# Stage A: layer normalisation moved from VectorE to ScalarE and the rotary sum moved from VectorE to GpSimd

A Trainium2 kernel in raw Bass, reviewed for correctness before it was run.

## The reference

~~~python
import numpy as np
import jax
import jax.numpy as jnp
def _softmax(x, axis=-1):
    return jax.nn.softmax(x, axis=axis)
def _gelu(x):
    return jax.nn.gelu(x, approximate=True)
def _silu(x):
    return jax.nn.silu(x)
def _sigmoid(x):
    return jax.nn.sigmoid(x)
def _layernorm(x, axis=-1, eps=1e-05):
    m = jnp.mean(x, axis=axis, keepdims=True)
    v = jnp.var(x, axis=axis, keepdims=True)
    return (x - m) / jnp.sqrt(v + eps)
def _scatter_add(tgt, idx, src, axis=0):
    return tgt.at[idx].add(src)
def _segment_sum(src, seg, n):
    return jax.ops.segment_sum(src, seg, n)
kernel_name = 'mk_prb_d1_jaxref_r4_92c536'
def setup_inputs(seed: int=0):
    np.random.seed(seed)
    _w = jnp.asarray
    def _L0_attn_setup():
        import jax, jax.numpy as jnp
        import numpy as np
        EMBED_DIM = 256
        NUM_HEADS = 16
        HEAD_DIM = EMBED_DIM // NUM_HEADS
        ROPE_BASE = 10000.0
        def rotate_half(x):
            d = x.shape[-1] // 2
            x1, x2 = (x[..., :d], x[..., d:])
            return jnp.concatenate((-x2, x1), axis=-1)
        key = jax.random.key(seed)
        k_x, k_wqkv, k_bqkv, k_wo, k_bo = jax.random.split(key, 5)
        C = EMBED_DIM
        x = jax.random.normal(k_x, (4, 512, C), dtype=jnp.float32)
        s = 1.0 / np.sqrt(C)
        W_qkv = jax.random.uniform(k_wqkv, (C, 3 * C), minval=-s, maxval=s, dtype=jnp.float32)
        b_qkv = jax.random.uniform(k_bqkv, (3 * C,), minval=-s, maxval=s, dtype=jnp.float32)
        W_out = jax.random.uniform(k_wo, (C, C), minval=-s, maxval=s, dtype=jnp.float32)
        b_out = jax.random.uniform(k_bo, (C,), minval=-s, maxval=s, dtype=jnp.float32)
        return {'x': x, 'W_qkv': W_qkv, 'b_qkv': b_qkv, 'W_out': W_out, 'b_out': b_out}
    _L0_attn_in = _L0_attn_setup()
    def _L0_ffn_setup():
        import jax, jax.numpy as jnp
        import numpy as np
        B, S, H = (2, 256, 256)
        E, F = (16, 128)
        G, TOPK_G, TOPK = (4, 2, 4)
        N_SHARED = 2
        ROUTE_SCALE = 1.0
        FS = N_SHARED * F
        def _gate(x, w_gate):
            T = x.shape[0]
            scores = jax.nn.sigmoid(x @ w_gate.T)
            sv = scores.reshape(T, G, E // G)
            group_scores = jax.lax.top_k(sv, 2)[0].sum(-1)
            top_groups = jax.lax.top_k(group_scores, TOPK_G)[1]
            allowed = jnp.zeros((T, G), dtype=bool).at[jnp.arange(T)[:, None], top_groups].set(True)
            masked = jnp.where(allowed[:, :, None], sv, -jnp.inf).reshape(T, E)
            _, idx = jax.lax.top_k(masked, TOPK)
            w = jnp.take_along_axis(scores, idx, axis=1)
            w = w / (w.sum(-1, keepdims=True) + 1e-06) * ROUTE_SCALE
            return (w, idx)
        def _swiglu(x, w1, w3, w2):
            return jax.nn.silu(x @ w1.T) * (x @ w3.T) @ w2.T
        key = jax.random.key(seed)
        ks = jax.random.split(key, 8)
        scale = 0.02
        return {'hidden_states': jax.random.normal(ks[0], (B, S, H), dtype=jnp.float32), 'w_gate': jax.random.normal(ks[1], (E, H), dtype=jnp.float32) * scale, 'w1_e': jax.random.normal(ks[2], (E, F, H), dtype=jnp.float32) * scale, 'w3_e': jax.random.normal(ks[3], (E, F, H), dtype=jnp.float32) * scale, 'w2_e': jax.random.normal(ks[4], (E, H, F), dtype=jnp.float32) * scale, 'w1_s': jax.random.normal(ks[5], (FS, H), dtype=jnp.float32) * scale, 'w3_s': jax.random.normal(ks[6], (FS, H), dtype=jnp.float32) * scale, 'w2_s': jax.random.normal(ks[7], (H, FS), dtype=jnp.float32) * scale}
    _L0_ffn_in = _L0_ffn_setup()
    _d = {'L0_attn_x': _L0_attn_in['x'], 'L0_attn_W_qkv': _L0_attn_in['W_qkv'], 'L0_attn_b_qkv': _L0_attn_in['b_qkv'], 'L0_attn_W_out': _L0_attn_in['W_out'], 'L0_attn_b_out': _L0_attn_in['b_out'], 'L0_ffn_w_gate': _L0_ffn_in['w_gate'], 'L0_ffn_w1_e': _L0_ffn_in['w1_e'], 'L0_ffn_w3_e': _L0_ffn_in['w3_e'], 'L0_ffn_w2_e': _L0_ffn_in['w2_e'], 'L0_ffn_w1_s': _L0_ffn_in['w1_s'], 'L0_ffn_w3_s': _L0_ffn_in['w3_s'], 'L0_ffn_w2_s': _L0_ffn_in['w2_s']}
    _x0 = _d['L0_attn_x']
    _d['L0_attn_x'] = jax.random.normal(jax.random.fold_in(jax.random.key(seed), 1), (4, 1024, 256), dtype=_x0.dtype)
    del _x0
    return _d
def reference(L0_attn_x, L0_attn_W_qkv, L0_attn_b_qkv, L0_attn_W_out, L0_attn_b_out, L0_ffn_w_gate, L0_ffn_w1_e, L0_ffn_w3_e, L0_ffn_w2_e, L0_ffn_w1_s, L0_ffn_w3_s, L0_ffn_w2_s):
    def _L0_attn_ref(x, W_qkv, b_qkv, W_out, b_out):
        import jax, jax.numpy as jnp
        import numpy as np
        EMBED_DIM = 256
        NUM_HEADS = 16
        HEAD_DIM = EMBED_DIM // NUM_HEADS
        ROPE_BASE = 10000.0
        def rotate_half(x):
            d = x.shape[-1] // 2
            x1, x2 = (x[..., :d], x[..., d:])
            return jnp.concatenate((-x2, x1), axis=-1)
        B, T, C = x.shape
        H, Dh = (NUM_HEADS, HEAD_DIM)
        qkv = (x @ W_qkv + b_qkv).reshape(B, T, 3, H, Dh).transpose(2, 0, 3, 1, 4)
        q, k, v = (qkv[0], qkv[1], qkv[2])
        inv_freq = 1.0 / ROPE_BASE ** (jnp.arange(0, Dh, 2, dtype=jnp.float32) / Dh)
        freqs = jnp.arange(T, dtype=jnp.float32)[:, None] * inv_freq[None, :]
        emb = jnp.concatenate((freqs, freqs), axis=-1)
        cos, sin = (jnp.cos(emb), jnp.sin(emb))
        q = q * cos + rotate_half(q) * sin
        k = k * cos + rotate_half(k) * sin
        scale = 1.0 / np.sqrt(Dh)
        attn = jax.nn.softmax(jnp.einsum('bhqd,bhkd->bhqk', q, k) * scale, axis=-1)
        out = jnp.einsum('bhqk,bhkd->bhqd', attn, v)
        out = out.transpose(0, 2, 1, 3).reshape(B, T, C)
        return out @ W_out + b_out
    def _L0_ffn_ref(hidden_states, w_gate, w1_e, w3_e, w2_e, w1_s, w3_s, w2_s):
        import jax, jax.numpy as jnp
        import numpy as np
        B, S, H = (2, 256, 256)
        E, F = (16, 128)
        G, TOPK_G, TOPK = (4, 2, 4)
        N_SHARED = 2
        ROUTE_SCALE = 1.0
        FS = N_SHARED * F
        def _gate(x, w_gate):
            T = x.shape[0]
            scores = jax.nn.sigmoid(x @ w_gate.T)
            sv = scores.reshape(T, G, E // G)
            group_scores = jax.lax.top_k(sv, 2)[0].sum(-1)
            top_groups = jax.lax.top_k(group_scores, TOPK_G)[1]
            allowed = jnp.zeros((T, G), dtype=bool).at[jnp.arange(T)[:, None], top_groups].set(True)
            masked = jnp.where(allowed[:, :, None], sv, -jnp.inf).reshape(T, E)
            _, idx = jax.lax.top_k(masked, TOPK)
            w = jnp.take_along_axis(scores, idx, axis=1)
            w = w / (w.sum(-1, keepdims=True) + 1e-06) * ROUTE_SCALE
            return (w, idx)
        def _swiglu(x, w1, w3, w2):
            return jax.nn.silu(x @ w1.T) * (x @ w3.T) @ w2.T
        shape = hidden_states.shape
        x = hidden_states.reshape(-1, H)
        weights, idx = _gate(x, w_gate)
        combine = (jax.nn.one_hot(idx, E, dtype=x.dtype) * weights[..., None]).sum(1)
        g = jax.nn.silu(jnp.einsum('th,efh->tef', x, w1_e))
        u = jnp.einsum('th,efh->tef', x, w3_e)
        routed = jnp.einsum('tef,ehf,te->th', g * u, w2_e, combine)
        shared = _swiglu(x, w1_s, w3_s, w2_s)
        return (routed + shared).reshape(shape)
    x = L0_attn_x
    xn = _layernorm(x, axis=-1)
    x = x + _L0_attn_ref(xn, L0_attn_W_qkv, L0_attn_b_qkv, L0_attn_W_out, L0_attn_b_out) + _L0_ffn_ref(xn, L0_ffn_w_gate, L0_ffn_w1_e, L0_ffn_w3_e, L0_ffn_w2_e, L0_ffn_w1_s, L0_ffn_w3_s, L0_ffn_w2_s)
    return x
_drawn_inputs = setup_inputs
def setup_inputs(seed=0):
    import zlib
    import numpy as np
    out = dict(_drawn_inputs(seed))
    spreads = {}
    factors = {'L0_attn_W_qkv': 5.048,
     'L0_ffn_w_gate': 8.0,
     'L0_ffn_w1_e': 8.0,
     'L0_ffn_w3_e': 8.0,
     'L0_ffn_w2_e': 8.0,
     'L0_ffn_w1_s': 3.383,
     'L0_ffn_w3_s': 3.348,
     'L0_ffn_w2_s': 3.351,
     'L0_attn_b_qkv': 3.683,
     'L0_attn_b_out': 7.065}
    for name, (base, spread) in spreads.items():
        noise = np.random.default_rng([zlib.crc32(name.encode()), seed]).standard_normal(out[name].shape)
        drawn = base * np.exp(spread * noise) if base else spread * noise
        out[name] = jnp.asarray(drawn.astype(out[name].dtype))
    for name, factor in factors.items():
        out[name] = (out[name] * factor).astype(out[name].dtype)
    return out
~~~

## The kernel before

This version passed the check below.

Parts that the change does not touch are left out, as marked.

~~~python
from contextlib import ExitStack
import numpy as np
import concourse.bass as bass
from concourse import mybir
F32 = mybir.dt.float32
BF16 = mybir.dt.bfloat16
F32R = mybir.dt.float32r
I32, U32 = mybir.dt.int32, mybir.dt.uint32
ALU = mybir.AluOpType
ACT = mybir.ActivationFunctionType
AX = mybir.AxisListType
P = 128
B, T, C = 4, 1024, 256
N = B * T
H, D = 16, 16
NT = N // P
TPB = T // P
CC = C // P
E, F = 16, 128
NS = 2
G, TOPG, TOPK = 4, 2, 4
NX = N * TOPK // P + E
RW = C + 1
EPS = 1e-5
ROPE_BASE = 10000.0
HG = 4
NG = B * H // HG
GR = HG * D
QH = T // 2
VW = D + 1
PARTS = 2
Q_PART = [0, 0, 1]
K_PART = [0, 1, 0]
TERMS = len(Q_PART)
KR = TERMS * D
MR = PARTS
LANE = 64
SCALE = D ** -0.5
def need(eng, sem, n):
    if isinstance(n, int) and n <= 0:
        return
    eng.wait_ge(sem, n)
def wait_alone(eng, sem, n, passed):
    eng.wait_ge(sem, n)
    eng.sem_inc(passed, 1)
class Chain:
    def __init__(self, eng, sem, passed=None):
# ... lines 48 to 61 left out
def rounds(eng, n, emit):
    emit(0)
    with eng.Fori(1, n) as j:
        emit(j)
def steps(eng, n, per, total, work):
    deepest = max(lag for lag, _ in work)
    def round_(j, count=per):
        for s in range(count):
            for lag, part in work:
                k = j * per + s - lag
                if isinstance(k, int) and not 0 <= k < total:
                    continue
                part(k, (s - lag) % per, j + (s - lag) // per)
# ... lines 75 to 78 left out
def stage_a(nc, x, w_qkvg, b_qkv, rope, s_q, s_k, s_v, s_xn, keep, first):
    W = 3 * C + E
    with ExitStack() as ctx:
        sb = lambda n, s, d=F32: ctx.enter_context(nc.sbuf_tensor(n, s, d))
        ps = lambda n, s: ctx.enter_context(nc.psum_tensor(n, s, F32))
        sem = lambda n: ctx.enter_context(nc.semaphore(n))
        xs = sb("xs", [P, NT, C])
        wsb = sb("wsb", [P, CC, W])
        brow = sb("brow", [1, W])
        brest = sb("brest", [1, W])
        bparts = [sb(f"bpart{n}", [1, W], BF16) for n in range(3)]
        bias3 = sb("bias3", [3, W], BF16)
        ones3 = sb("ones3", [3, P], BF16)
        ropesb = sb("ropesb", [P, TPB, 2, D])
        ident = keep["ident"]
        bnst = sb("bnst", [P, NT, 6])
        mv = sb("mv", [P, NT, 2])
        var = sb("var", [P, NT])
        std = sb("std", [P, NT])
        rstd = sb("rstd", [P, NT])
        nwt = sb("nwt", [P, NT])
        xn = sb("xn_a", [P, 4, C])
        xt = sb("xt_a", [P, 2, CC, P])
        qks = sb("qks", [P, 2, 2 * C])
        rc = sb("rc", [P, 2, 2 * C])
        rs = sb("rs", [P, 2, 2 * C])
        qr = sb("qr", [P, 2, 2 * C])
        stg = sb("stg", [P, 2, PARTS, 4, 4 * P], F32R)
        vst = sb("vst", [P, 2, H, VW])
        lg = sb("lg", [P, NT, E])
        gb = {n: sb("g_" + n, sh) for n, sh in dict(
            ex=[P, TPB, E], sc=[P, TPB, E], hi=[P, TPB * G, 2], lo=[P, TPB * G, 2], m1=[P, TPB * G],
            m2=[P, TPB * G], gs=[P, TPB, G], gt=[P, TPB, G, G], ge=[P, TPB, G, G], lt4=[P, G, G],
            rank=[P, TPB, G], ok=[P, TPB, G], ms=[P, TPB, E], top=[P, TPB, 8], a=[P, TPB, PAD + E], bq=[P, TPB, PAD + E],
            c=[P, TPB, PAD + E], ex2=[P, TPB, PAD + E], cnt=[P, TPB], ws=[P, TPB],
            kth=[P, TOPK], mw=[P, TPB, TOPK, E]).items()}
        pT = [ps(f"pT{i}", [P, 512]) for i in range(2)]
        pQ = [ps(f"pQ{i}", [P, 512]) for i in range(2)]
        pV = [ps(f"pV{i}", [P, 512]) for i in range(2)]
        pR = [ps(f"pR{i}", [P, 512]) for i in range(2)]
        x_in = [sem(f"x_in{b}") for b in range(B)]
        w_in, c_in, b_in, b3_in = sem("w_in"), sem("c_in"), sem("b_in"), sem("b3_in")
        id_ok, ones_ok, bp_ok = sem("id_ok"), sem("ones_ok"), sem("bp_ok")
        b0_ok, brest_ok, stats_ok = sem("b0_ok"), sem("brest_ok"), sem("stats_ok")
        dve_own, pool_own = sem("dve_own_a"), sem("pool_own_a")
        var_ok, std_ok = sem("var_ok"), sem("std_ok")
        xn_ok, xT_ok, xt_ok = sem("xn_ok"), sem("xT_ok"), sem("xt_ok")
        qk_ok, qks_ok, vg_ok, vs_ok = sem("qk_ok"), sem("qks_ok"), sem("vg_ok"), sem("vs_ok")
        rc_ok, rs_ok, qr_ok, qrT_ok = sem("rc_ok"), sem("rs_ok"), sem("qr_ok"), sem("qrT_ok")
        p1_ok, p2_ok = sem("p1_ok"), sem("p2_ok")
        st_out = [sem(f"st_out{i}") for i in range(2)]
        v_out = [sem(f"v_out{i}") for i in range(2)]
        xn_out = [sem(f"xn_out{i}") for i in range(4)]
        lg_ok, ex_ok, ex_used = sem("lg_ok"), sem("ex_ok"), sem("ex_used")
        sel_ok, mats_ok = sem("sel_ok"), sem("mats_ok")
        passed, passed_dve = sem("passed_a"), sem("passed_dve_a")
        block = ctx.enter_context(nc.Block())
        x_tiles = x.rearrange("b (n p) c -> b p n c", p=P)
        TURN, PROJ, ROT, BACK = 2, 3, 4, 6
        @block.sync
        def _(sp):
            sp.dma_start(brow[:, 0:3 * C], b_qkv.rearrange("(a c) -> a c", a=1)).then_inc(b_in, 16)
            sp.dma_start(xs[:, 0:TPB, :], x_tiles[0]).then_inc(x_in[0], 16)
            sp.dma_start(wsb[:], w_qkvg.rearrange("(c p) n -> p c n", p=P)).then_inc(w_in, 16)
            for b in range(1, B):
                sp.dma_start(xs[:, b * TPB:(b + 1) * TPB, :], x_tiles[b]).then_inc(x_in[b], 16)
            sp.dma_start(ropesb[:], rope.rearrange("(n p) a d -> p n a d", p=P)).then_inc(c_in, 16)
            sp.wait_ge(bp_ok, 3)
            for n in range(3):
                sp.dma_start(bias3[n:n + 1, :], bparts[n][:]).then_inc(b3_in, 16)
            def store_xn(k, t, b):
                sp.wait_ge(xn_ok, k + 1)
                sp.dma_start(s_xn[bass.ds(k * P, P), :], xn[:, t % 4, :]).then_inc(xn_out[t % 4], 16)
            def store_v(k, t, b):
                sp.wait_ge(vs_ok, k + 1)
                sp.dma_start(s_v[bass.ds(k * P, P), :, :], vst[:, t % 2, :, :]).then_inc(v_out[t % 2], 16)
            def store_parts(k, t, b):
                if isinstance(k, int) and k == NT - BACK + 1:
                    for i in range(2):
                        sp.wait_ge(st_out[i], STORES * 16 * (B - 1))
# ... lines 159 to 164 left out
                for part in range(PARTS):
                    for blk in range(4):
                        heads = slice((blk % 2) * H // 2, (blk % 2 + 1) * H // 2)
                        if blk < 2:
                            dst = s_q[hh, bass.ds(b, 1), part, :, heads, :]
                        else:
                            dst = s_k[bass.ds(b, 1), part, :, heads, hh * QH:(hh + 1) * QH]
                        sp.dma_start(dst.rearrange("b d h t -> (b h) d t"), stg[:, hh, part, blk, :].bitcast(F32))\
                            .then_inc(st_out[hh], 16)
            steps(sp, B, TPB, NT, [(0, store_xn), (PROJ, store_v), (BACK, store_parts)])
            for i in range(2):
                sp.wait_ge(v_out[i], 16 * NT // 2)
            load_values(sp, s_v, first["vt"], 0, 0, first["v_in"])
            for i in range(2):
                sp.wait_ge(st_out[i], STORES * 16 * B)
                sp.wait_ge(xn_out[2 * i], 16 * NT // 4)
                sp.wait_ge(xn_out[2 * i + 1], 16 * NT // 4)
        @block.gpsimd
        def _(pool):
            own = Chain(pool, pool_own)
            own.link(nc.gpsimd.memset(ident[:], 0.0))
            nc.gpsimd.affine_select(out=ident[:], in_=ident[:], compare_op=ALU.not_equal, fill=1.0, base=0,
                                    pattern=[[-1, P]], channel_multiplier=1).then_inc(id_ok, 1)
            nc.gpsimd.memset(ones3[:], 1.0).then_inc(ones_ok, 1)
            nc.gpsimd.memset(vst[:], 1.0).then_inc(ones_ok, 1)
            nc.gpsimd.memset(keep["ones"][:], 1.0).then_inc(mats_ok, 1)
            below = keep["below"]
            own.link(nc.gpsimd.memset(below[:], 1.0))
            nc.gpsimd.affine_select(out=below[:], in_=below[:], compare_op=ALU.is_gt, fill=0.0, base=0,
                                    pattern=[[1, P]], channel_multiplier=-1).then_inc(mats_ok, 1)
            pool.wait_ge(mats_ok, 2)
            for buf in range(2):
                for par in range(2):
                    rows = slice(par * LANE + LANE // 2, (par + 1) * LANE)
                    nc.gpsimd.memset(first["kt"][buf][rows, :, :].bitcast(F32), -1.0).then_inc(mats_ok, 1)
            pool.wait_ge(mats_ok, 6)
            pool.wait_ge(c_in, 16)
            def sines(k, t, b):
                sl = t % 2
                pool.wait_ge(qks_ok, k + 1)
                need(pool, qr_ok, k - 1)
                src = qks[:, sl, :].rearrange("p (h d) -> p h d", d=D)
                dst = rs[:, sl, :].rearrange("p (h d) -> p h d", d=D)
                sn = ropesb[:, t, 1:2, :]
                hd = D // 2
                nc.gpsimd.tensor_tensor(dst[:, :, 0:hd], src[:, :, hd:D],
                                        sn[:, :, 0:hd].to_broadcast([P, 2 * H, hd]), ALU.mult)
                nc.gpsimd.tensor_tensor(dst[:, :, hd:D], src[:, :, 0:hd],
                                        sn[:, :, hd:D].to_broadcast([P, 2 * H, hd]), ALU.mult).then_inc(rs_ok, 1)
                nc.gpsimd.tensor_tensor(rc[:, sl, :].rearrange("p (h d) -> p h d", d=D), src,
                                        ropesb[:, t, 0:1, :].to_broadcast([P, 2 * H, D]), ALU.mult).then_inc(rc_ok, 1)
            steps(pool, B, TPB, NT, [(PROJ, sines)])
        @block.vector
        def _(dve):
            own = Chain(dve, dve_own)
            v = nc.vector
            v.memset(brow[:, 3 * C:W], 0.0).then_inc(b0_ok, 1)
            dve.wait_ge(bp_ok, 1)
            dve.wait_ge(b_in, 16)
            dve.wait_ge(b0_ok, 1)
            v.tensor_tensor(brest[:], brow[:], bparts[0][:], ALU.subtract).then_inc(brest_ok, 1)
            dve.wait_ge(bp_ok, 2)
            dve.wait_ge(brest_ok, 1)
            v.tensor_tensor(bparts[2][:], brest[:], bparts[1][:], ALU.subtract).then_inc(bp_ok, 1)
            def spread(t0, t1):
                for t in range(t0, t1):
                    last = v.bn_aggr(mv[:, t, :], bnst[:, t, :])
                own.link(last)
                v.tensor_scalar(var[:, t0:t1], mv[:, t0:t1, 1], EPS, None, ALU.add).then_inc(var_ok, 1)
            def inverse_root(t0, t1, n):
                dve.wait_ge(std_ok, n)
                r_, w_, v_ = rstd[:, t0:t1], nwt[:, t0:t1], var[:, t0:t1]
                own.link(v.reciprocal(r_, std[:, t0:t1]))
                own.link(v.tensor_tensor(w_, r_, r_, ALU.mult))
                own.link(v.tensor_tensor(w_, w_, v_, ALU.mult))
                own.link(v.tensor_scalar(w_, w_, -0.5, 1.5, ALU.mult, ALU.add))
                own.link(v.tensor_tensor(r_, r_, w_, ALU.mult))
            dve.wait_ge(x_in[0], 16)
            for t in range(TPB):
                last = v.bn_stats(bnst[:, t, :], xs[:, t, :])
            own.link(last)
            spread(0, TPB)
            inverse_root(0, TPB, 1)
            own.link(v.memset(gb["lt4"][:], 0.0))
            for n in ("bq", "a", "c", "ex2"):
                own.link(v.memset(gb[n][:, :, 0:PAD], 0.0))
            for g in range(1, G):
                own.link(v.memset(gb["lt4"][:, g, 0:g], 1.0))
            for n in range(TOPK):
                own.link(v.memset(gb["kth"][:, n:n + 1], n + 1.0))
            dve.wait_ge(c_in, 16)
            setup = own.n
            def other_stats(k, t, b):
                if not isinstance(k, int):
                    return
                if t < 6:
                    for n in range(TPB + 4 * t, TPB + 4 * t + 4):
                        dve.wait_ge(x_in[n // TPB], 16)
                        last = v.bn_stats(bnst[:, n, :], xs[:, n, :])
                    if t == 5:
                        last.then_inc(stats_ok, 1)
                if t == 6:
                    dve.wait_ge(stats_ok, 1)
                    for n in range(TPB, NT):
                        last = v.bn_aggr(mv[:, n, :], bnst[:, n, :])
                    last.then_inc(stats_ok, 1)
                    dve.wait_ge(stats_ok, 2)
                    v.tensor_scalar(var[:, TPB:NT], mv[:, TPB:NT, 1], EPS, None, ALU.add).then_inc(var_ok, 1)
                if t == 7:
                    own.base, own.n = setup, 0
                    inverse_root(TPB, NT, 2)
            def normalise(k, t, b):
                need(dve, xT_ok, k - 3)
                need(dve, xn_out[t % 4], (b * TPB // 4 + t // 4) * 16)
                pick = lambda a: a.rearrange("p a b -> p (a b)")
                v.tensor_scalar(xn[:, t % 4, :], pick(xs[:, bass.ds(k, 1), :]),
                                pick(mv[:, bass.ds(k, 1), 0:1]), rstd[:, bass.ds(k, 1)],
                                ALU.subtract, ALU.mult).then_inc(xn_ok, 1)
            def rotate(k, t, b):
                dve.wait_ge(rc_ok, k + 1)
                dve.wait_ge(rs_ok, k + 1)
                need(dve, qrT_ok, k - 1)
                v.tensor_tensor(qr[:, t % 2, :], rc[:, t % 2, :], rs[:, t % 2, :], ALU.add).then_inc(qr_ok, 1)
            def rest(k, t, b):
                dve.wait_ge(p1_ok, k + 1)
                c0 = (t % 4) * P
                v.tensor_tensor(stg[:, t // 4, 1, :, c0:c0 + P], pR[t % 2][:, :].rearrange("p (k n) -> p k n", k=4),
                                stg[:, t // 4, 0, :, c0:c0 + P].bitcast(F32), ALU.subtract).then_inc(p2_ok, 1)
            def routing(k, t, b):
                if t == 3:
                    own.base, own.n = setup + ROOT_LINKS + b * ROUTE_LINKS, 0
                for piece in {3: (0, 1), 4: (2, 3), 5: (4, 5), 6: (6,), 7: (7,)}.get(t, ()):
                    route(nc, dve, own, gb, keep, b, piece, ex_ok, ex_used, sel_ok, passed_dve)
                assert t != TPB - 1 or own.n == ROUTE_LINKS, own.n
            steps(dve, B, TPB, NT, [(0, normalise), (0, other_stats), (BACK, rest), (ROT, rotate), (TPB, routing)])
            own.base, own.n = setup + ROOT_LINKS + B * ROUTE_LINKS, 0
            dve.wait_ge(sel_ok, B)
            own.link(v.tensor_reduce(keep["cntf"][:], keep["sel"][:].rearrange("p n e -> p e n"), AX.X, ALU.add))
            v.tensor_copy(keep["cnt"][:], keep["cntf"][:])
        @block.scalar
        def _(act):
            act.wait_ge(b_in, 16)
            act.wait_ge(b0_ok, 1)
            nc.scalar.activation(bparts[0][:], brow[:], ACT.Copy).then_inc(bp_ok, 1)
            act.wait_ge(brest_ok, 1)
            nc.scalar.activation(bparts[1][:], brest[:], ACT.Copy).then_inc(bp_ok, 1)
            act.wait_ge(ones_ok, 2)
            act.wait_ge(var_ok, 1)
            nc.scalar.activation(std[:, 0:TPB], var[:, 0:TPB], ACT.Sqrt).then_inc(std_ok, 1)
            def root(k, t, b):
                if isinstance(k, int) and t == 6:
                    act.wait_ge(var_ok, 2)
                    nc.scalar.activation(std[:, TPB:NT], var[:, TPB:NT], ACT.Sqrt).then_inc(std_ok, 1)
            def turn(k, t, b):
                act.wait_ge(xT_ok, k + 1)
                need(act, vg_ok, k - 1)
                nc.scalar.activation(xt[:, t % 2, :, :], pT[t % 2][:, 0:C].rearrange("p (c n) -> p c n", c=CC),
                                     ACT.Copy).then_inc(xt_ok, 1)
            def take(k, t, b):
                act.wait_ge(qk_ok, k + 1)
                need(act, qr_ok, k - 1)
                nc.scalar.activation(qks[:, t % 2, :], pQ[t % 2][:, :], ACT.Copy).then_inc(qks_ok, 1)
                act.wait_ge(vg_ok, k + 1)
                need(act, v_out[t % 2], (b * TPB // 2 + t // 2) * 16)
                nc.scalar.activation(vst[:, t % 2, :, 0:D],
                                     pV[t % 2][:, 0:C].rearrange("p (h d) -> p h d", d=D), ACT.Copy)\
                    .then_inc(vs_ok, 1)
                nc.scalar.activation(lg[:, bass.ds(k, 1), :], pV[t % 2][:, C:C + E].unsqueeze(1), ACT.Copy)\
                    .then_inc(lg_ok, 1)
                if t == TPB - 1:
                    act.wait_ge(lg_ok, k + 1)
                    need(act, ex_used, b)
                    nc.scalar.activation(gb["ex"][:], lg[:, bass.ds(b * TPB, TPB), :], ACT.Exp, scale=-1.0)\
                        .then_inc(ex_ok, 1)
            def part1(k, t, b):
                act.wait_ge(qrT_ok, k + 1)
                if t % 4 == 0:
                    need(act, st_out[t // 4], b * STORES * 16)
                c0 = (t % 4) * P
                nc.scalar.activation(stg[:, t // 4, 0, :, c0:c0 + P],
                                     pR[t % 2][:, :].rearrange("p (k n) -> p k n", k=4), ACT.Copy)\
                    .then_inc(p1_ok, 1)
            steps(act, B, TPB, NT, [(0, root), (BACK, part1), (TURN, turn), (PROJ, take)])
        @block.tensor
        def _(pe):
            pe.wait_ge(id_ok, 1)
            pe.wait_ge(ones_ok, 1)
            pe.wait_ge(w_in, 16)
            pe.wait_ge(b3_in, 48)
            def turn(k, t, b):
                pe.wait_ge(xn_ok, k + 1)
                need(pe, xt_ok, k - 1)
                for c in range(CC):
                    mm = pe.transpose(pT[t % 2][:, c * P:(c + 1) * P], xn[:, t % 4, c * P:(c + 1) * P], ident[:])
                mm.then_inc(xT_ok, 1)
            def project(k, t, b):
                pe.wait_ge(xt_ok, k + 1)
# ... lines 362 to 369 left out
                for c in range(CC):
                    mm = pe.matmul(pV[t % 2][:, 0:C + E], xt[:, t % 2, c, :], wsb[:, c, 2 * C:W],
                                   start=False, stop=(c == CC - 1))
                mm.then_inc(vg_ok, 1)
            def back(k, t, b):
                pe.wait_ge(qr_ok, k + 1)
                need(pe, p2_ok, k - 1)
                for blk in range(4):
                    mm = pe.transpose(pR[t % 2][:, blk * P:(blk + 1) * P], qr[:, t % 2, blk * P:(blk + 1) * P],
                                      ident[:])
                mm.then_inc(qrT_ok, 1)
            steps(pe, B, TPB, NT, [(BACK, back), (TURN, turn), (PROJ, project)])
ROOT_LINKS, ROUTE_LINKS = 5, 42
STORES = 4 * PARTS
PAD = 8
def route(nc, dve, own, gb, keep, b, piece, ex_ok, ex_used, sel_ok, passed):
    v = nc.vector
    tt = lambda o, x, y, op: own.link(v.tensor_tensor(o, x, y, op))
    bc = lambda a, shape: a.to_broadcast(shape)
    hi, lo, gs = gb["hi"], gb["lo"], gb["gs"]
    rows = bass.ds(b * TPB, TPB)
    if piece == 0:
        dve.wait_ge(ex_ok, b + 1)
        own.link(v.tensor_scalar(gb["sc"][:], gb["ex"][:], 1.0, None, ALU.add))
        v.reciprocal(gb["sc"][:], gb["sc"][:]).then_inc(ex_used, 1)
# ... lines 395 to 404 left out
    if piece == 2:
# ... lines 406 to 408 left out
        tt(gb["ge"][:], other, mine, ALU.is_equal)
        tt(gb["ge"][:], gb["ge"][:], bc(gb["lt4"][:].unsqueeze(1), [P, TPB, G, G]), ALU.mult)
        tt(gb["gt"][:], gb["gt"][:], gb["ge"][:], ALU.add)
        own.link(v.tensor_reduce(gb["rank"][:], gb["gt"][:], AX.X, ALU.add))
        own.link(v.tensor_scalar(gb["ok"][:], gb["rank"][:], float(TOPG), None, ALU.is_lt))
    if piece == 3:
        ok = bc(gb["ok"][:].unsqueeze(3), [P, TPB, G, E // G])
        g4 = lambda n: gb[n][:].rearrange("p n (g q) -> p n g q", g=G)
        tt(g4("ms"), g4("sc"), ok, ALU.mult)
        own.link(v.tensor_scalar(gb["ok"][:], gb["ok"][:], -1.0, None, ALU.add))
        own.link_alone(v.tensor_tensor(g4("ms"), g4("ms"), ok, ALU.add), passed)
# ... lines 420 to 422 left out
    if piece == 4:
# ... lines 424 to 426 left out
        own.link(v.tensor_reduce(gb["cnt"][:], gb["a"][:, :, PAD:], AX.X, ALU.add))
        own.link(v.tensor_scalar(gb["cnt"][:], gb["cnt"][:], -1.0, float(TOPK), ALU.mult, ALU.add))
    if piece == 5:
        running_count(v, own, gb, "bq")
        tt(gb["c"][:, :, PAD:], gb["ms"][:], bc(gb["cnt"][:].unsqueeze(2), [P, TPB, E]), ALU.is_le)
        tt(gb["bq"][:, :, PAD:], gb["bq"][:, :, PAD:], gb["c"][:, :, PAD:], ALU.mult)
        tt(gb["a"][:, :, PAD:], gb["a"][:, :, PAD:], gb["bq"][:, :, PAD:], ALU.add)
        v.tensor_copy(keep["sel"][:, rows, :], gb["a"][:, :, PAD:]).then_inc(sel_ok, 1)
    if piece == 6:
        running_count(v, own, gb, "a")
        mk, k3 = keep["mk"][:, rows, :, :], [P, TPB, TOPK, E]
        own.link(v.tensor_tensor(gb["mw"][:], bc(gb["ms"][:].unsqueeze(2), k3),
                                 bc(gb["kth"][:].unsqueeze(1).unsqueeze(3), k3), ALU.is_equal))
        tt(mk, gb["mw"][:], bc(gb["a"][:, :, PAD:].unsqueeze(2), k3), ALU.mult)
    if piece == 7:
        k3 = [P, TPB, TOPK, E]
        tt(gb["a"][:, :, PAD:], gb["a"][:, :, PAD:], gb["sc"][:], ALU.mult)
        own.link(v.tensor_reduce(gb["ws"][:], gb["a"][:, :, PAD:], AX.X, ALU.add))
        own.link(v.tensor_scalar(gb["ws"][:], gb["ws"][:], 1e-6, None, ALU.add))
# ... lines 446 to 453 left out
QUADS = 16
KC = T // P
LOAD, LATE = 16 * 8, 16 * 4
AHEAD = 20
SWITCH = (32 - AHEAD) // 2
ROWS1, ROWS0 = SWITCH, SWITCH + 8
ORDER = [2, 0, 1, 3]
# ... lines 461 to 536 left out
Q_RUNS = [(0, 1, 2), (1, 1, 1)]
K_RUNS = [(0, 2, 1), (0, 1, 1)]
# ... lines 539 to 554 left out
def stage_b(nc, s_q, s_k, s_v, s_o, s_xn, s_xg, w13, w2, w_out, b_out, keep, first):
    with ExitStack() as ctx:
        sb = lambda n, s, d=F32: ctx.enter_context(nc.sbuf_tensor(n, s, d))
        sem = lambda n: ctx.enter_context(nc.semaphore(n))
# ... lines 559 to 569 left out
        pm = [ctx.enter_context(nc.psum_tensor(f"pm{i}", [P, 2, 512], F32)) for i in range(2)]
        pst = [ctx.enter_context(nc.psum_tensor(f"pst{i}", [P, 512], F32)) for i in range(3)]
        po = ctx.enter_context(nc.psum_tensor("po", [P, 512], F32))
# ... lines 573 to 603 left out
        FIRST = AHEAD + 1
        FIRST_ROWS = 18
        before = [sum(len(uses(i)) for i in range(k)) for k in range(QUADS + 1)]
        PER = before[QUADS]
# ... lines 608 to 667 left out
        @block.gpsimd
        def _(pool):
            own = Chain(pool, pool_own, passed)
            planned = Chain(pool, plan_own, passed)
            plan_counters(nc, planned, plan, counters_ok)
            def split(n, half, last_use):
                own.base, own.n = n, 0
                wait_alone(pool, mx_free, last_use + 1, passed)
                whole = mx[:, half, :].rearrange("p (u c) -> p u c", u=2)
                own.link(nc.gpsimd.tensor_copy(mp[:, half, :, 0, :], whole))
                nc.gpsimd.tensor_tensor(mp[:, half, :, 1, :], whole, mp[:, half, :, 0, :].bitcast(F32), ALU.subtract)\
                    .then_inc(mp_ok, 1)
            def fetch(n, sl, uses):
                if not (isinstance(uses, int) and uses == 0):
                    wait_alone(pool, plan_out[sl], 64 * uses, passed)
                pool.dma_start(plan["rows"][:, sl, 0, 0:C], s_xn[bass.ds(n * P, P), :]).then_inc(row_in[sl], 16)
            def send(n, sl, uses):
                nc.gpsimd.tensor_copy(plan["slot"][:, sl, :], keep["where"][:, bass.ds(n * TOPK, TOPK)])\
                    .then_inc(slot_ok, 1)
                nc.gpsimd.tensor_copy(plan["rows"][:, sl, :, C:RW], plan["tok"][:, bass.ds(n, 1), :].rearrange("p a k -> p k a"))\
                    .then_inc(slot_ok, 1)
                wait_alone(pool, row_in[sl], 16 * (uses + 1), passed)
                nc.gpsimd.tensor_copy(plan["rows"][:, sl, 1:TOPK, 0:C],
                                      plan["rows"][:, sl, 0:1, 0:C].to_broadcast([P, TOPK - 1, C])).then_inc(slot_ok, 1)
                wait_alone(pool, slot_ok, 3 * (n + 1), passed)
                for k in range(TOPK):
                    pool.indirect_dma_start(
                        out=s_xg, out_offset=bass.IndirectOffsetOnAxis(ap=plan["slot"][:, sl, k:k + 1], axis=0),
                        in_=plan["rows"][:, sl, k, :], in_offset=None).then_inc(plan_out[sl], 16)
            split(0, 0, 15)
            plan_offsets(nc, planned, plan, nt_ok, sums_ok)
            plan_pads(nc, planned, plan, keep, pads_ok, inside_ok)
            def send_pads():
                for r in range(2):
                    ids = plan["jt"][:, r * 8:(r + 1) * 8].rearrange("p (a k) -> p a k", a=2)
                    planned.link(nc.gpsimd.tensor_copy(plan["rows"][:, :, :, C], ids))
                    for c in range(8):
                        pool.indirect_dma_start(
                            out=s_xg, in_=plan["rows"][:, c // 4, c % 4, :], in_offset=None,
                            out_offset=bass.IndirectOffsetOnAxis(ap=plan["vacant"][:, r * 8 + c:r * 8 + c + 1], axis=0))\
                            .then_inc(pads_out, 16)
                    wait_alone(pool, pads_out, 128 * (r + 1), passed)
            def body(j):
                for gg in range(2):
                    g = j * 2 + gg
                    for half in (1, 0):
# ... lines 714 to 722 left out
                        elif i == 0:
                            wait_alone(pool, keep_ok, 2, passed)
                            plan_places(nc, planned, plan, keep)
                        elif i == 1:
# ... lines 727 to 731 left out
            for i in range(2):
                wait_alone(pool, plan_out[i], 64 * NT // 2, passed)
        @block.scalar
        def _(act):
            def body(j):
                for gg in range(2):
                    g = j * 2 + gg
                    for k in range(QUADS):
                        q = g * QUADS + k
                        need(act, pv_ok, q - 1)
                        for i in range(4):
                            act.wait_ge(st_ok, q * 4 + i + 1)
                            nc.scalar.activation(pr[:, (k % 2) * 4 + ORDER[i], :], pst[bank(gg, k, i)][:, :], ACT.Exp,
                                                 scale=SCALE).then_inc(exp_ok, 1)
                            if k % 8 == 1 and i == 0:
                                u = 2 * g + k // 8 - 1
# ... lines 748 to 760 left out
        def _(dve):
# ... lines 762 to 766 left out
            def maxrows(use, slot, half, sent):
                dve.wait_ge(mx_full, use + 1)
                need(dve, mrow_in[half], 32 * sent)
                nc.vector.tensor_copy(mrow[:, half, :], pm[slot][0:16 * PARTS, 0, 0:P]).then_inc(mx_free, 1)
            def normalise(use, slot, half, u, outs):
                dve.wait_ge(mx_full, use + 1)
                o = pm[slot][:, 0, :].rearrange("p (m w) -> p m w", w=32)
# ... lines 774 to 776 left out
                nc.vector.tensor_tensor(on[:, half, :, :, :].rearrange("p n h d -> p (n h) d"), o[:, :, 0:D],
                                        rec[:].unsqueeze(2).to_broadcast([P, 16, D]), ALU.mult).then_inc(mx_free, 1)
            planned = Chain(dve, plan_dve)
            for use in range(FIRST):
# ... lines 781 to 920 left out
BUF_D, EARLY = 8, 4
# ... lines 922 to 927 left out
def stage_c(nc, x, s_xn, s_o, s_xg, s_y, keep):
    PER, HALF = 8, 4
    with ExitStack() as ctx:
        sb = lambda n, s, d=F32: ctx.enter_context(nc.sbuf_tensor(n, s, d))
        sem = lambda n: ctx.enter_context(nc.semaphore(n))
# ... lines 933 to 941 left out
        pT, pG, pH, pY = ([ctx.enter_context(nc.psum_tensor(f"c_{n}{i}", [P, 512], F32)) for i in range(2)]
# ... lines 943 to 950 left out
        UP, HT, DOWN = 1, 3, 4
        @block.sync
        def _(sp):
            for k in range(EARLY):
                load_token_tile(sp, x, s_xn, s_o, keep, k, k)
            def load(k, t, j):
                need(sp, xT_ok, k - PER + 1)
                need(sp, slot_ok, k - PER + 1)
                sp.dma_start(xg[:, t, :], s_xg[bass.ds(k * P, P), :]).then_inc(g_in[t], 16)
            steps(sp, NX // PER, PER, NX, [(0, load)])
        @block.gpsimd
        def _(pool):
            def place(k, t, j):
                wait_alone(pool, g_in[t], 16 * (j + 1), passed)
                if not isinstance(j, int):
                    wait_alone(pool, y_out[t % 4], 16 * (2 * j + t // 4 - 1), passed)
                nc.gpsimd.tensor_copy(slot[:, t:t + 1], xg[:, t, C:RW]).then_inc(slot_ok, 1)
            def store(k, t, j):
                wait_alone(pool, slot_ok, k + 1, passed)
                wait_alone(pool, ys_ok, k + 1, passed)
                pool.indirect_dma_start(
                    out=s_y, out_offset=bass.IndirectOffsetOnAxis(ap=slot[:, t:t + 1], axis=0),
                    in_=ys[:, t % 4, :], in_offset=None).then_inc(y_out[t % 4], 16)
            steps(pool, NX // PER, PER, NX, [(DOWN, store), (0, place)])
            for i in range(4):
                wait_alone(pool, y_out[i], 16 * NX // 4, passed)
        @block.scalar
        def _(act):
            def turned(k, t, j):
                act.wait_ge(xT_ok, k + 1)
                need(act, gu_ok, k - 1)
                nc.scalar.activation(xt[:, t % 2, :, :], pT[t % 2][:, 0:C].rearrange("p (c n) -> p c n", c=CC),
# ... lines 983 to 1005 left out
        def _(pe):
            pe.wait_ge(keep["w_in"], 64)
            LOOK = 4
# ... lines 1009 to 1012 left out
            def chosen(t):
                return bass.ds(pe.snap(expert[t], min_val=0, max_val=E - 1), 1)
            def turn(k, t, j):
                pe.wait_ge(g_in[t], 16 * (j + 1))
                need(pe, xt_ok, k - 1)
                for c in range(CC):
                    mm = pe.transpose(pT[t % 2][:, c * P:(c + 1) * P], xg[:, t, c * P:(c + 1) * P], ident[:])
                mm.then_inc(xT_ok, 1)
            def up(k, t, j):
                pe.wait_ge(xt_ok, k + 1)
# ... lines 1023 to 1039 left out
def stage_d(nc, x, s_xn, s_o, s_y, out, keep):
    PER, HALF, BUF = 8, 4, BUF_D
    used = lambda t, j, n: j * PER // n + t // n
    with ExitStack() as ctx:
        sb = lambda n, s, d=F32: ctx.enter_context(nc.sbuf_tensor(n, s, d))
        sem = lambda n: ctx.enter_context(nc.semaphore(n))
# ... lines 1046 to 1055 left out
        pT, pG, pH, pA = ([ctx.enter_context(nc.psum_tensor(f"d_{n}{i}", [P, 512], F32)) for i in range(2)]
# ... lines 1057 to 1065 left out
        UP, HT, SUM, DOWN = 1, 3, 3, 4
        @block.sync
        def _(sp):
# ... lines 1069 to 1078 left out
            def store(k, t, j):
                sp.wait_ge(ys_ok, k + 1)
                sp.dma_start(od[bass.ds(k * P, P), :], ys[:, t % 2, :]).then_inc(y_out[t % 2], 16)
            steps(sp, NT // PER, PER, NT, [(0, load), (0, load_y), (DOWN + 1, store)])
            for i in range(2):
                sp.wait_ge(y_out[i], 16 * NT // 2)
        @block.scalar
        def _(act):
            def turned(k, t, j):
                act.wait_ge(xT_ok, k + 1)
                need(act, pa_ok, k - BUF + 1)
                nc.scalar.activation(xot[:, t % BUF, :, :], pT[t % 2][:, :].rearrange("p (k n) -> p k n", k=4), ACT.Copy)\
# ... lines 1091 to 1099 left out
        def _(dve):
# ... lines 1101 to 1112 left out
            def gated(k, t, j):
                dve.wait_ge(sg_ok, k + 1)
                need(dve, hT_ok, k - 1)
                v.tensor_tensor(hb[:, t % 2, :, :],
                                pG[t % 2][:, :].rearrange("p (s g f) -> p s g f", s=NS, g=2)[:, :, 1, :],
                                sg[:, t % 2, :, :], ALU.mult).then_inc(hb_ok, 1)
            def combine(k, t, j):
                own.base, own.n = k * TOPK, 0
# ... lines 1121 to 1133 left out
        def _(pe):
            def turn(k, t, j):
                pe.wait_ge(in_ok[t % BUF], 48 * (used(t, j, BUF) + 1))
                need(pe, xt_ok, k - 1)
                for n in range(4):
                    mm = pe.transpose(pT[t % 2][:, n * P:(n + 1) * P],
                                      xo[:, t % BUF, n // 2, (n % 2) * P:(n % 2 + 1) * P], ident[:])
                mm.then_inc(xT_ok, 1)
            def up(k, t, j):
                pe.wait_ge(xt_ok, k + 1)
# ... lines 1144 to 1165 left out
def program(nc, x, w_qkvg, b_qkv, rope, w13, w2, w_out, b_out, out):
    s_q = nc.dram_tensor("s_q", [2, B, PARTS, D, H, QH], F32).ap()
    s_k = nc.dram_tensor("s_k", [B, PARTS, D, H, T], F32).ap()
    s_v = nc.dram_tensor("s_v", [N, H, VW], F32).ap()
    s_xn = nc.dram_tensor("s_xn", [N, C], F32).ap()
    s_o = nc.dram_tensor("s_o", [N, C], F32).ap()
    s_xg = nc.dram_tensor("s_xg", [NX * P, RW], F32).ap()
    s_y = nc.dram_tensor("s_y", [N * TOPK + E * P, C], F32).ap()
    with ExitStack() as ctx:
        sb = lambda n, shape, d=F32: ctx.enter_context(nc.sbuf_tensor(n, shape, d))
        keep = dict(
# ... lines 1177 to 1186 left out
            in_ok=[ctx.enter_context(nc.semaphore(f"in_ok{i}")) for i in range(BUF_D)],
            w_in=ctx.enter_context(nc.semaphore("w_in_c")))
        first = dict(
            qt=sb("qt0", [P, 2, HG // 2, QH], F32R), kt=[sb(f"kt{i}", [P, HG // 2, T], F32R) for i in range(2)],
            vt=sb("vt0", [P, KC, HG * VW]),
            qk_in=ctx.enter_context(nc.semaphore("qk_in0")),
            late_in=ctx.enter_context(nc.semaphore("late_in0")), v_in=ctx.enter_context(nc.semaphore("v_in0")))
# ... lines 1194 to 1205 left out
def kernel(L0_attn_x, L0_attn_W_qkv, L0_attn_b_qkv, L0_attn_W_out, L0_attn_b_out, L0_ffn_w_gate, L0_ffn_w1_e,
# ... lines 1207 to 1223 left out
    aps = {n: nc.dram_tensor(n, v.shape, mybir.dt.from_np(v.dtype), kind="ExternalInput").ap()
           for n, v in arrays.items()}
    out = nc.dram_tensor("out", [B, T, C], F32, kind="ExternalOutput").ap()
# ... lines 1227 to 1229 left out
~~~

## The change

The change takes load off VectorE in the projection stage. Each tile is now normalised by one ScalarE `Identity` activation, with `rstd` as its scale and a precomputed `shift = -mean * rstd` as its bias. The rotary sum `rc + rs` moves to GpSimd, which already produces both terms. A new semaphore, `root_ok`, tells ScalarE when `rstd` and `shift` are ready, once for the first batch and once for the other three.

~~~diff
--- before.py
+++ after.py
@@ -96,8 +96,9 @@
         var = sb("var", [P, NT])
         std = sb("std", [P, NT])
         rstd = sb("rstd", [P, NT])
         nwt = sb("nwt", [P, NT])
+        shift = sb("shift", [P, NT])
         xn = sb("xn_a", [P, 4, C])
         xt = sb("xt_a", [P, 2, CC, P])
         qks = sb("qks", [P, 2, 2 * C])
         rc = sb("rc", [P, 2, 2 * C])
@@ -120,9 +121,9 @@
         w_in, c_in, b_in, b3_in = sem("w_in"), sem("c_in"), sem("b_in"), sem("b3_in")
         id_ok, ones_ok, bp_ok = sem("id_ok"), sem("ones_ok"), sem("bp_ok")
         b0_ok, brest_ok, stats_ok = sem("b0_ok"), sem("brest_ok"), sem("stats_ok")
         dve_own, pool_own = sem("dve_own_a"), sem("pool_own_a")
-        var_ok, std_ok = sem("var_ok"), sem("std_ok")
+        var_ok, std_ok, root_ok = sem("var_ok"), sem("std_ok"), sem("root_ok")
         xn_ok, xT_ok, xt_ok = sem("xn_ok"), sem("xT_ok"), sem("xt_ok")
         qk_ok, qks_ok, vg_ok, vs_ok = sem("qk_ok"), sem("qks_ok"), sem("vg_ok"), sem("vs_ok")
         rc_ok, rs_ok, qr_ok, qrT_ok = sem("rc_ok"), sem("rs_ok"), sem("qr_ok"), sem("qrT_ok")
         p1_ok, p2_ok = sem("p1_ok"), sem("p2_ok")
@@ -201,9 +202,8 @@
             pool.wait_ge(c_in, 16)
             def sines(k, t, b):
                 sl = t % 2
                 pool.wait_ge(qks_ok, k + 1)
-                need(pool, qr_ok, k - 1)
                 src = qks[:, sl, :].rearrange("p (h d) -> p h d", d=D)
                 dst = rs[:, sl, :].rearrange("p (h d) -> p h d", d=D)
                 sn = ropesb[:, t, 1:2, :]
                 hd = D // 2
@@ -212,8 +212,12 @@
                 nc.gpsimd.tensor_tensor(dst[:, :, hd:D], src[:, :, 0:hd],
                                         sn[:, :, hd:D].to_broadcast([P, 2 * H, hd]), ALU.mult).then_inc(rs_ok, 1)
                 nc.gpsimd.tensor_tensor(rc[:, sl, :].rearrange("p (h d) -> p h d", d=D), src,
                                         ropesb[:, t, 0:1, :].to_broadcast([P, 2 * H, D]), ALU.mult).then_inc(rc_ok, 1)
+                pool.wait_ge(rs_ok, k + 1)
+                pool.wait_ge(rc_ok, k + 1)
+                need(pool, qrT_ok, k - 1)
+                nc.gpsimd.tensor_tensor(qr[:, sl, :], rc[:, sl, :], rs[:, sl, :], ALU.add).then_inc(qr_ok, 1)
             steps(pool, B, TPB, NT, [(PROJ, sines)])
         @block.vector
         def _(dve):
             own = Chain(dve, dve_own)
@@ -238,8 +242,11 @@
                 own.link(v.tensor_tensor(w_, r_, r_, ALU.mult))
                 own.link(v.tensor_tensor(w_, w_, v_, ALU.mult))
                 own.link(v.tensor_scalar(w_, w_, -0.5, 1.5, ALU.mult, ALU.add))
                 own.link(v.tensor_tensor(r_, r_, w_, ALU.mult))
+                own.link(v.scalar_tensor_tensor(out=shift[:, t0:t1], in0=mv[:, t0:t1, 0], scalar=-1.0, in1=r_,
+                                                op0=ALU.mult, op1=ALU.mult))
+                dve.sem_inc(root_ok, 1)
             dve.wait_ge(x_in[0], 16)
             for t in range(TPB):
                 last = v.bn_stats(bnst[:, t, :], xs[:, t, :])
             own.link(last)
@@ -272,20 +279,8 @@
                     v.tensor_scalar(var[:, TPB:NT], mv[:, TPB:NT, 1], EPS, None, ALU.add).then_inc(var_ok, 1)
                 if t == 7:
                     own.base, own.n = setup, 0
                     inverse_root(TPB, NT, 2)
-            def normalise(k, t, b):
-                need(dve, xT_ok, k - 3)
-                need(dve, xn_out[t % 4], (b * TPB // 4 + t // 4) * 16)
-                pick = lambda a: a.rearrange("p a b -> p (a b)")
-                v.tensor_scalar(xn[:, t % 4, :], pick(xs[:, bass.ds(k, 1), :]),
-                                pick(mv[:, bass.ds(k, 1), 0:1]), rstd[:, bass.ds(k, 1)],
-                                ALU.subtract, ALU.mult).then_inc(xn_ok, 1)
-            def rotate(k, t, b):
-                dve.wait_ge(rc_ok, k + 1)
-                dve.wait_ge(rs_ok, k + 1)
-                need(dve, qrT_ok, k - 1)
-                v.tensor_tensor(qr[:, t % 2, :], rc[:, t % 2, :], rs[:, t % 2, :], ALU.add).then_inc(qr_ok, 1)
             def rest(k, t, b):
                 dve.wait_ge(p1_ok, k + 1)
                 c0 = (t % 4) * P
                 v.tensor_tensor(stg[:, t // 4, 1, :, c0:c0 + P], pR[t % 2][:, :].rearrange("p (k n) -> p k n", k=4),
@@ -295,9 +290,9 @@
                     own.base, own.n = setup + ROOT_LINKS + b * ROUTE_LINKS, 0
                 for piece in {3: (0, 1), 4: (2, 3), 5: (4, 5), 6: (6,), 7: (7,)}.get(t, ()):
                     route(nc, dve, own, gb, keep, b, piece, ex_ok, ex_used, sel_ok, passed_dve)
                 assert t != TPB - 1 or own.n == ROUTE_LINKS, own.n
-            steps(dve, B, TPB, NT, [(0, normalise), (0, other_stats), (BACK, rest), (ROT, rotate), (TPB, routing)])
+            steps(dve, B, TPB, NT, [(0, other_stats), (BACK, rest), (TPB, routing)])
             own.base, own.n = setup + ROOT_LINKS + B * ROUTE_LINKS, 0
             dve.wait_ge(sel_ok, B)
             own.link(v.tensor_reduce(keep["cntf"][:], keep["sel"][:].rearrange("p n e -> p e n"), AX.X, ALU.add))
             v.tensor_copy(keep["cnt"][:], keep["cntf"][:])
@@ -314,8 +309,16 @@
             def root(k, t, b):
                 if isinstance(k, int) and t == 6:
                     act.wait_ge(var_ok, 2)
                     nc.scalar.activation(std[:, TPB:NT], var[:, TPB:NT], ACT.Sqrt).then_inc(std_ok, 1)
+            def normalise(k, t, b):
+                if isinstance(k, int) and k in (0, TPB):
+                    act.wait_ge(root_ok, 1 + k // TPB)
+                need(act, xT_ok, k - 3)
+                need(act, xn_out[t % 4], (b * TPB // 4 + t // 4) * 16)
+                pick = lambda a: a.rearrange("p a b -> p (a b)")
+                nc.scalar.activation(xn[:, t % 4, :], pick(xs[:, bass.ds(k, 1), :]), ACT.Identity,
+                                     bias=shift[:, bass.ds(k, 1)], scale=rstd[:, bass.ds(k, 1)]).then_inc(xn_ok, 1)
             def turn(k, t, b):
                 act.wait_ge(xT_ok, k + 1)
                 need(act, vg_ok, k - 1)
                 nc.scalar.activation(xt[:, t % 2, :, :], pT[t % 2][:, 0:C].rearrange("p (c n) -> p c n", c=CC),
@@ -343,9 +346,9 @@
                 c0 = (t % 4) * P
                 nc.scalar.activation(stg[:, t // 4, 0, :, c0:c0 + P],
                                      pR[t % 2][:, :].rearrange("p (k n) -> p k n", k=4), ACT.Copy)\
                     .then_inc(p1_ok, 1)
-            steps(act, B, TPB, NT, [(0, root), (BACK, part1), (TURN, turn), (PROJ, take)])
+            steps(act, B, TPB, NT, [(0, root), (0, normalise), (BACK, part1), (TURN, turn), (PROJ, take)])
         @block.tensor
         def _(pe):
             pe.wait_ge(id_ok, 1)
             pe.wait_ge(ones_ok, 1)
@@ -378,9 +381,9 @@
                     mm = pe.transpose(pR[t % 2][:, blk * P:(blk + 1) * P], qr[:, t % 2, blk * P:(blk + 1) * P],
                                       ident[:])
                 mm.then_inc(qrT_ok, 1)
             steps(pe, B, TPB, NT, [(BACK, back), (TURN, turn), (PROJ, project)])
-ROOT_LINKS, ROUTE_LINKS = 5, 42
+ROOT_LINKS, ROUTE_LINKS = 6, 42
 STORES = 4 * PARTS
 PAD = 8
 def route(nc, dve, own, gb, keep, b, piece, ex_ok, ex_used, sel_ok, passed):
     v = nc.vector
~~~

## The check

The check is the build for the chip, then a run in the instruction-level simulator with its race detector on. The run must end, and the outputs must be finite and agree with the reference within bounds. The ways it can end:

A. it passes
B. a data race: two accesses to the same memory (SBUF, PSUM or DRAM) that nothing orders, a PSUM bank conflict among them
C. a semaphore race: a wait that different increments can meet, or an increment or clear that is not ordered with a wait and can change what the wait sees
D. deadlock or hang: instructions wait on each other for ever, whether the build finds the cycle, the simulator stops, or the run times out
E. NaN or inf turns up in an output or on the way
F. wrong values: finite, but they differ from the reference by more than the check allows
G. a read of memory that was never written or still holds another tile's data, or an access out of bounds
H. the build refuses the kernel: no space, an operand or instruction that the hardware rules do not allow, or a check of the builder such as low-precision accumulation
I. the chip stops the program with an error

## The review, before the run

**`rstd` and `shift` (least trusted).** VectorE writes both in `inverse_root`, first for columns 0..7 and then for 8..31. ScalarE now reads them in `normalise`. Previously reader and writer shared one engine, so this edge is new.

The writer side is sound. Each `own.link` waits for its instruction, and only then does `dve.sem_inc(root_ok, 1)` run. The counter reaches 1 before VectorE's steps and 2 at its step 7.

The reader side is `if isinstance(k, int) and k in (0, TPB): act.wait_ge(root_ok, 1 + k // TPB)`. `steps` calls `round_(0)` with a Python int, then `round_(j)` inside `eng.Fori(1, n)`, where `j` is a register. At lag 0, `k = j * per + s`.
- In round 0, `k` is an int from 0 to 7.
- `k = 8` arrives in the first loop trip, where `k` is an expression, so the test is false.
- In the tail, `j = 4` gives `k >= 32`, which is skipped at lag 0.

`other_stats` and `root` rely on the same fact to run once only. So `wait_ge(root_ok, 1)` is emitted, and the wait for 2 is never emitted.

Another edge could still order `normalise(8)` after the second `inverse_root`.
- `root` waits for `var_ok` 2, which VectorE raises at step 6, before the second `inverse_root`.
- `normalise(8)` needs `xT_ok >= 5`, from PE `turn(4)` at PE step 6, and `xn_out[0] >= 32`, from the store of tile 4. Neither depends on VectorE step 7.
- The first `p2_ok` increment after `inverse_root` is `rest(1)`, which makes `p2_ok` 2. PE first asks for 2 in `back(3)`, at PE step 9. ScalarE learns of it in `part1(3)`, which follows `normalise(9)`.
- Pool no longer waits on VectorE at all. ScalarE's `take(4)` depends only on PE step 7, Pool and early stores.

So the reads of columns 8 and 9 of `rstd` and `shift` are unordered against VectorE's writes. From tile 10 the `p2_ok` path orders them.

In time, ScalarE runs about ten activations between `part1(0)` and `normalise(8)`. VectorE needs six tiny linked operations after `rest(0)`. The values are therefore probably right in the run, and an ordering-based detector still has a pair to report.

**`xs` on ScalarE.** ScalarE never waits on `x_in`. VectorE waited on all four before raising `var_ok` to 2, and `root` waits on that before tile 8. Batch 0 is covered by `root_ok` 1. Safe.

**`xn` slots.** `need(act, xT_ok, k - 3)` and the `xn_out` wait moved over unchanged and cover the four slots. Safe.

**`rs`, `rc`, `qks`, `qr`.** The removed `need(pool, qr_ok, k - 1)` is replaced transitively: `qks_ok >= k + 1` comes from `take(k)`, which waited for `qr_ok >= k - 1`. Pool waits for `rs_ok` and `rc_ok` before the sum. `need(pool, qrT_ok, k - 1)` protects the two `qr` slots. Safe.

**Counts.** `inverse_root` now has six links and `ROOT_LINKS` is 6, so the bases for `route` and the final reduction agree. `qr_ok` has one incrementing engine and 32 increments.

**Deadlock.** `normalise(s)` needs PE step s-2, which needs ScalarE step s-4 or earlier. `part1(s-6)` needs Pool step s-3, which needs `take(s-6)` at ScalarE step s-3. At start-up the first `Sqrt` precedes the steps. VectorE reaches step 6 without ScalarE's steps. No cycle.

**Operands and numerics.** `Identity` with `[P, 1]` scale and bias is a legal activation form, and the Trainium skill's ScalarE page lists identity in every table set. A register offset on both pointers is new on ScalarE; VectorE used the same form. `x * rstd - mean * rstd` differs from the old form by rounding only. Pool touches no PSUM here.

A 2%, B 90%, C 2%, D 1%, E 1%, F 1%, G 1%, H 2%, I 0%.

Forecast: B

## The result

The version failed with a data race.

~~~text
RaceCondition: Single-core race (core 0)
READ(shift) without proper synchronization with prior op WRITE(shift) which is DVE instruction #94, but this READ is only synchronized with DVE instructions through #87.
Prior Instruction I-705 : DVE TensorScalarPtr wait:S[dve_own_a]>=25 out=[dt.float32@shift_set+8:[[32, 128], [1, 24]]] in=[dt.float32@mv_set+16:[[64, 128], [2, 24]], -1, dt.float32@rstd_set+8:[[32, 128], [1, 24]]] op0=AluOpType.mult reverse0=False op1=AluOpType.mult reverse1=False apply_transpose=False is_tensor_scalar_addr=False is_scalar_tensor_tensor=True is_tensor_tensor_scan=False negate_second_output=False  update:S[dve_own_a]++1
Current Instruction I-1172 : ACT Activation out=[dt.float32@xn_a_set:[[1024, 128], [1, 256]]] in=[dt.float32@xs_set:R[Activation_tmp_1164][[8192, 128], [1, 256]], dt.float32@shift_set:R[Activation_tmp_1168][[32, 128], [1, 1]], dt.float32@rstd_set:R[Activation_tmp_1170][[32, 128], [1, 1]], 0] func=ActivationFunctionType.Identity  update:S[xn_ok]++1
  F
~~~

## The repair

A later version passed the same check. Against the failing version:

~~~diff
--- before.py
+++ after.py
@@ -305,20 +305,20 @@
             nc.scalar.activation(bparts[1][:], brest[:], ACT.Copy).then_inc(bp_ok, 1)
             act.wait_ge(ones_ok, 2)
             act.wait_ge(var_ok, 1)
             nc.scalar.activation(std[:, 0:TPB], var[:, 0:TPB], ACT.Sqrt).then_inc(std_ok, 1)
             def root(k, t, b):
                 if isinstance(k, int) and t == 6:
                     act.wait_ge(var_ok, 2)
                     nc.scalar.activation(std[:, TPB:NT], var[:, TPB:NT], ACT.Sqrt).then_inc(std_ok, 1)
             def normalise(k, t, b):
-                if isinstance(k, int) and k in (0, TPB):
-                    act.wait_ge(root_ok, 1 + k // TPB)
+                if t == 0:
+                    act.wait_ge(root_ok, 1 if isinstance(k, int) and k == 0 else 2)
                 need(act, xT_ok, k - 3)
                 need(act, xn_out[t % 4], (b * TPB // 4 + t // 4) * 16)
                 pick = lambda a: a.rearrange("p a b -> p (a b)")
                 nc.scalar.activation(xn[:, t % 4, :], pick(xs[:, bass.ds(k, 1), :]), ACT.Identity,
                                      bias=shift[:, bass.ds(k, 1)], scale=rstd[:, bass.ds(k, 1)]).then_inc(xn_ok, 1)
             def turn(k, t, b):
                 act.wait_ge(xT_ok, k + 1)
                 need(act, vg_ok, k - 1)
                 nc.scalar.activation(xt[:, t % 2, :, :], pT[t % 2][:, 0:C].rearrange("p (c n) -> p c n", c=CC),
~~~

## Why

**The fault.** The guard in the new `normalise` is `if isinstance(k, int) and k in (0, TPB):` with `act.wait_ge(root_ok, 1 + k // TPB)`. `steps` forms `k = j * per + s - lag`. The lag here is 0 and `steps` emits the first round with a Python int, so `k` is an int for tiles 0 to 7. Tile 8 comes from the `Fori` body, where `k` is an expression. The wait for `root_ok` 1 is emitted, and the wait for 2 is never emitted. The tool's read has the form `shift_set:R[Activation_tmp_1168]`, a register offset, which fits the loop body.

**The write.** It is `shift_set+8` with 24 columns, so the second `inverse_root(TPB, NT, 2)`. The setup makes 20 links: 1 for `bn_stats`, 1 in `spread`, 6 in the first `inverse_root`, 1 + 4 + 3 + 4 for the memsets. The fifth link of the second call is then number 25, which matches `wait:S[dve_own_a]>=25` on the sixth.

**The two ordinals.** Counting VectorE's data instructions, without waits and semaphore steps:
- 3 for the bias, 8 `bn_stats`, 8 `bn_aggr`, 1 for `var`, 6 in `inverse_root`, 12 memsets: 38.
- Steps 0 to 5 add 24 `bn_stats`: 62.
- Step 6 adds 24 `bn_aggr` (86), then `var` for tiles 8 to 31 as #87, then `rest(0)` as #88.
- Step 7 adds the six operations of `inverse_root`, #89 to #94. The last writes `shift`.

So #87 is the instruction that raises `var_ok` to 2. ScalarE waits for that in `root`, and nothing later carries it past #87 before tile 8.

**The read.** The output `xn_a_set` has no offset, so it is slot 0 and `t` is 0 or 4. Tile 12 already follows `part1(3)`, which through `back(3)` and `p2_ok` 2 is ordered after `rest(1)`, #95. Later trips are further on still. Only tile 8 fits "through #87". By the same count tile 9 is ordered only through #88. `rstd` is read by the same activation and last written by #93. The tool stopped at `shift` and names neither of these other exposures.

**The repair.** The condition becomes `if t == 0:`, and the wait becomes `act.wait_ge(root_ok, 1 if isinstance(k, int) and k == 0 else 2)`. `t` is a Python number in every emission, so the loop body now holds a wait for 2 before tiles 8, 16 and 24. `root_ok` never falls, so the later trips pass at once.

VectorE raises the semaphore with `dve.sem_inc(root_ok, 1)` after the chain's last link has waited for its instruction. The wait therefore orders both `rstd` and `shift` before the read. This is a cure and not a silenced check.

It adds no cycle. The second increment needs `std_ok` 2 from `root` and `rest(0)` needs `part1(0)`, and both of those precede step 8 on ScalarE.

The repair leaves all other changed lines alone: the `Identity` activation, `ROOT_LINKS` at 6, and the GpSimd sum with its waits. They passed the check as they stand.

**Not settled.** The body of `Chain` and the end of `steps` are left out above. The run stopped at the race, so whether the values would have come out right in the failing version is not shown.

## On a chip

It could do harm: the Trainium skill's page "Trainium Architecture — The Big Picture" says that engines run in parallel and synchronise only through semaphores, so ScalarE could read `shift` and `rstd` for tiles 8 and 9 before VectorE has written them, and normalise with wrong numbers. By the code, ScalarE runs about ten activations between `part1(0)` and that read while VectorE needs six small operations after `rest(0)`, so the right values may often be there. No chip run is shown.

## The review in hindsight

The review was right and chose the right letter. The deciding step was to expand `k = j * per + s` round by round: "`k = 8` arrives in the first loop trip, where `k` is an expression, so the test is false."

It then searched for any other edge that could order tile 8 after the second `inverse_root`, and found that `var_ok` 2 comes too early and `p2_ok` 2 reaches ScalarE too late. The tool's "only synchronized with DVE instructions through #87" agrees with that search, since #87 is the `var` write. Its estimate that the values were "probably right in the run" was neither confirmed nor refuted.

## What to carry to other kernels

When a consumer moves to another engine, the program order and same-engine waits that protected it no longer reach it, and each producer phase needs an edge, its own wait or one that can be traced, that orders it before the reads on the new engine. Where a helper emits the first round with Python ints and the rest in a hardware loop, a guard such as `isinstance(k, int) and k in (...)` drops every case that falls in the loop. List which values are ints and confirm that each intended wait is really emitted. A wait for a fixed count on a semaphore that only rises may stand in the loop body and, once met, is met at once on later trips.
